# Phase C routed experts: PSUM banks for the token-tile transposes, and slot rows for unused tiles

A Trainium2 kernel in raw Bass, reviewed for correctness before it was run.

## The reference

~~~python
import numpy as np
import jax
import jax.numpy as jnp
def _softmax(x, axis=-1):
    return jax.nn.softmax(x, axis=axis)
def _gelu(x):
    return jax.nn.gelu(x, approximate=True)
def _silu(x):
    return jax.nn.silu(x)
def _sigmoid(x):
    return jax.nn.sigmoid(x)
def _layernorm(x, axis=-1, eps=1e-05):
    m = jnp.mean(x, axis=axis, keepdims=True)
    v = jnp.var(x, axis=axis, keepdims=True)
    return (x - m) / jnp.sqrt(v + eps)
def _scatter_add(tgt, idx, src, axis=0):
    return tgt.at[idx].add(src)
def _segment_sum(src, seg, n):
    return jax.ops.segment_sum(src, seg, n)
kernel_name = 'mk_decoder_postln_d1_seqx_r8_cb9560'
def setup_inputs(seed: int=0):
    np.random.seed(seed)
    _w = jnp.asarray
    def _rec_inputs():
        import jax
        import jax.numpy as jnp
        _rk = jax.random.key(seed)
        x = -0.0003929 + 0.9999 * jax.random.normal(jax.random.fold_in(_rk, 1), (32, 56, 256), jnp.float32)
        _lenS = 56 - jax.random.randint(jax.random.fold_in(_rk, 7), (32,), 0, max(1, 56 // 4) + 1, jnp.int32)
        _lenS2 = 1500 - jax.random.randint(jax.random.fold_in(_rk, 8), (32,), 0, max(1, 1500 // 4) + 1, jnp.int32)
        _ctx_1024P = jax.random.normal(jax.random.fold_in(_rk, 11), (32, 16, 128), jnp.float32)
        _ctx_1024c = jax.random.dirichlet(jax.random.fold_in(_rk, 511), 0.3 * jnp.ones((16,), jnp.float32), (32, 1500))
        _ctx_1024t = jnp.einsum('bsk,bkd->bsd', _ctx_1024c, _ctx_1024P)
        _ctx_1024t = _ctx_1024t * jax.lax.rsqrt(jnp.mean(jnp.square(_ctx_1024t)) + 1e-12) * 0.953939
        ctx_1024 = -0.000494167 + 1.00018 * (_ctx_1024t + 0.3 * jax.random.normal(jax.random.fold_in(_rk, 611), (32, 1500, 128), jnp.float32))
        _validS = jnp.arange(56)[None, :] < _lenS[:, None]
        _validS2 = jnp.arange(1500)[None, :] < _lenS2[:, None]
        _causal = jnp.tril(jnp.ones((56, 56), dtype=bool))
        mask_BxS2_bf1 = jnp.ones((32, 1500), dtype=bool)
        return (x, ctx_1024, mask_BxS2_bf1)
    x, ctx_1024, mask_BxS2_bf1 = _rec_inputs()
    def _L0_attn_setup():
        import jax, jax.numpy as jnp
        import numpy as np
        IN_FEATURES = 256
        HEAD_NUM = 64
        D = IN_FEATURES // HEAD_NUM
        SCALE = float(np.sqrt(D))
        key = jax.random.key(seed)
        ks = jax.random.split(key, 9)
        F = IN_FEATURES
        x = jax.random.normal(ks[0], (4, 128, F), dtype=jnp.float32)
        w = lambda k: jax.random.normal(k, (F, F), dtype=jnp.float32) * 0.02
        b = lambda k: jax.random.normal(k, (F,), dtype=jnp.float32) * 0.01
        return {'x': x, 'Wq': w(ks[1]), 'bq': b(ks[2]), 'Wk': w(ks[3]), 'bk': b(ks[4]), 'Wv': w(ks[5]), 'bv': b(ks[6]), 'Wo': w(ks[7]), 'bo': b(ks[8])}
    _L0_attn_all = _L0_attn_setup()
    _L0_attn_in = {k: v for k, v in _L0_attn_all.items() if k in ('Wq', 'bq', 'Wk', 'bk', 'Wv', 'bv', 'Wo', 'bo')}
    del _L0_attn_all
    def _L0_xattn_setup():
        import jax, jax.numpy as jnp
        import numpy as np
        N_HEADS = 16
        N_KV_HEADS = 8
        HEAD_DIM = 128
        D_TEXT = 256
        D_VISION = 128
        GROUPS = N_HEADS // N_KV_HEADS
        key = jax.random.key(seed)
        ks = jax.random.split(key, 6)
        B, T_text, T_vis = (4, 256, 72)
        text_hidden = jax.random.normal(ks[0], (B, T_text, D_TEXT), dtype=jnp.float32)
        vision_tokens = jax.random.normal(ks[1], (B, T_vis, D_VISION), dtype=jnp.float32)
        vision_mask = jnp.ones((B, T_vis), dtype=bool)
        s = 0.02
        Wq = jax.random.normal(ks[2], (D_TEXT, N_HEADS * HEAD_DIM), dtype=jnp.float32) * s
        Wk = jax.random.normal(ks[3], (D_VISION, N_KV_HEADS * HEAD_DIM), dtype=jnp.float32) * s
        Wv = jax.random.normal(ks[4], (D_VISION, N_KV_HEADS * HEAD_DIM), dtype=jnp.float32) * s
        Wo = jax.random.normal(ks[5], (N_HEADS * HEAD_DIM, D_TEXT), dtype=jnp.float32) * s
        return {'text_hidden': text_hidden, 'vision_tokens': vision_tokens, 'vision_mask': vision_mask, 'Wq': Wq, 'Wk': Wk, 'Wv': Wv, 'Wo': Wo}
    _L0_xattn_all = _L0_xattn_setup()
    _L0_xattn_in = {k: v for k, v in _L0_xattn_all.items() if k in ('Wq', 'Wk', 'Wv', 'Wo')}
    del _L0_xattn_all
    def _L0_ffn_setup():
        import jax, jax.numpy as jnp
        import numpy as np
        E = 8
        TOP_K = 2
        H = 256
        I_MOE = 176
        I_SH = 704
        B, S = (2, 256)
        def _moe_forward(hidden_states, router_weight, gate_up_proj, down_proj, sh_gate_w, sh_up_w, sh_down_w, shared_gate_w):
            b, s, h = hidden_states.shape
            x = hidden_states.reshape(-1, h)
            shared = jnp.einsum('ti,hi->th', jax.nn.silu(x @ sh_gate_w.T) * (x @ sh_up_w.T), sh_down_w)
            logits = x @ router_weight.T
            probs = jax.nn.softmax(logits.astype(jnp.float32), axis=-1)
            top_v, top_i = jax.lax.top_k(probs, TOP_K)
            top_v = top_v / top_v.sum(axis=-1, keepdims=True)
            combine = (jax.nn.one_hot(top_i, E, dtype=top_v.dtype) * top_v[..., None]).sum(axis=1)
            out = jnp.zeros_like(x)
            for e in range(E):
                gu = x @ gate_up_proj[e].T
                gate, up = (gu[:, :I_MOE], gu[:, I_MOE:])
                cur = jax.nn.silu(gate) * up @ down_proj[e].T
                out = out + cur * combine[:, e:e + 1]
            out = out + jax.nn.sigmoid(x @ shared_gate_w.T) * shared
            return out.reshape(b, s, h)
        key = jax.random.key(seed)
        ks = jax.random.split(key, 8)
        scale = 0.02
        return {'hidden_states': jax.random.normal(ks[0], (B, S, H), dtype=jnp.float32), 'router_weight': jax.random.normal(ks[1], (E, H), dtype=jnp.float32) * scale, 'gate_up_proj': jax.random.normal(ks[2], (E, 2 * I_MOE, H), dtype=jnp.float32) * scale, 'down_proj': jax.random.normal(ks[3], (E, H, I_MOE), dtype=jnp.float32) * scale, 'sh_gate_w': jax.random.normal(ks[4], (I_SH, H), dtype=jnp.float32) * scale, 'sh_up_w': jax.random.normal(ks[5], (I_SH, H), dtype=jnp.float32) * scale, 'sh_down_w': jax.random.normal(ks[6], (H, I_SH), dtype=jnp.float32) * scale, 'shared_gate_w': jax.random.normal(ks[7], (1, H), dtype=jnp.float32) * scale}
    _L0_ffn_all = _L0_ffn_setup()
    _L0_ffn_in = {k: v for k, v in _L0_ffn_all.items() if k in ('router_weight', 'gate_up_proj', 'down_proj', 'sh_gate_w', 'sh_up_w', 'sh_down_w', 'shared_gate_w')}
    del _L0_ffn_all
    return {'x': x, 'ctx_1024': ctx_1024, 'mask_BxS2_bf1': mask_BxS2_bf1, 'L0_attn_Wq': _L0_attn_in['Wq'], 'L0_attn_bq': _L0_attn_in['bq'], 'L0_attn_Wk': _L0_attn_in['Wk'], 'L0_attn_bk': _L0_attn_in['bk'], 'L0_attn_Wv': _L0_attn_in['Wv'], 'L0_attn_bv': _L0_attn_in['bv'], 'L0_attn_Wo': _L0_attn_in['Wo'], 'L0_attn_bo': _L0_attn_in['bo'], 'L0_xattn_Wq': _L0_xattn_in['Wq'], 'L0_xattn_Wk': _L0_xattn_in['Wk'], 'L0_xattn_Wv': _L0_xattn_in['Wv'], 'L0_xattn_Wo': _L0_xattn_in['Wo'], 'L0_ffn_router_weight': _L0_ffn_in['router_weight'], 'L0_ffn_gate_up_proj': _L0_ffn_in['gate_up_proj'], 'L0_ffn_down_proj': _L0_ffn_in['down_proj'], 'L0_ffn_sh_gate_w': _L0_ffn_in['sh_gate_w'], 'L0_ffn_sh_up_w': _L0_ffn_in['sh_up_w'], 'L0_ffn_sh_down_w': _L0_ffn_in['sh_down_w'], 'L0_ffn_shared_gate_w': _L0_ffn_in['shared_gate_w']}
def reference(x, ctx_1024, mask_BxS2_bf1, L0_attn_Wq, L0_attn_bq, L0_attn_Wk, L0_attn_bk, L0_attn_Wv, L0_attn_bv, L0_attn_Wo, L0_attn_bo, L0_xattn_Wq, L0_xattn_Wk, L0_xattn_Wv, L0_xattn_Wo, L0_ffn_router_weight, L0_ffn_gate_up_proj, L0_ffn_down_proj, L0_ffn_sh_gate_w, L0_ffn_sh_up_w, L0_ffn_sh_down_w, L0_ffn_shared_gate_w):
    import jax
    import jax.numpy as jnp
    def _L0_attn_ref(x, Wq, bq, Wk, bk, Wv, bv, Wo, bo):
        import jax, jax.numpy as jnp
        import numpy as np
        IN_FEATURES = 256
        HEAD_NUM = 64
        D = IN_FEATURES // HEAD_NUM
        SCALE = float(np.sqrt(D))
        B, S, F = x.shape
        d = D
        h = F // d
        q = x @ Wq + bq
        k = x @ Wk + bk
        v = x @ Wv + bv
        def to_heads(t):
            return t.reshape(B, S, d, h).transpose(0, 2, 1, 3)
        q, k, v = (to_heads(q), to_heads(k), to_heads(v))
        scores = jnp.einsum('bdsh,bdth->bdst', q, k) / SCALE
        weights = jax.nn.softmax(scores, axis=-1)
        feats = jnp.einsum('bdst,bdth->bdsh', weights, v)
        feats = feats.transpose(0, 2, 1, 3).reshape(B, S, F)
        return feats @ Wo + bo
    def _L0_xattn_ref(text_hidden, vision_tokens, vision_mask, Wq, Wk, Wv, Wo):
        import jax, jax.numpy as jnp
        import numpy as np
        N_HEADS = 16
        N_KV_HEADS = 8
        HEAD_DIM = 128
        D_TEXT = 256
        D_VISION = 128
        GROUPS = N_HEADS // N_KV_HEADS
        B, T_text, _ = text_hidden.shape
        T_vis = vision_tokens.shape[1]
        scale = jnp.float32(np.sqrt(HEAD_DIM))
        q = (text_hidden @ Wq).reshape(B, T_text, N_HEADS, HEAD_DIM).transpose(0, 2, 1, 3)
        k = (vision_tokens @ Wk).reshape(B, T_vis, N_KV_HEADS, HEAD_DIM).transpose(0, 2, 1, 3)
        v = (vision_tokens @ Wv).reshape(B, T_vis, N_KV_HEADS, HEAD_DIM).transpose(0, 2, 1, 3)
        k = jnp.repeat(k, GROUPS, axis=1)
        v = jnp.repeat(v, GROUPS, axis=1)
        scores = jnp.einsum('bhtd,bhsd->bhts', q, k) / scale
        mask = vision_mask[:, None, None, :]
        scores = jnp.where(mask, scores, -jnp.inf)
        attn = jax.nn.softmax(scores, axis=-1)
        attn = jnp.nan_to_num(attn, nan=0.0)
        out = jnp.einsum('bhts,bhsd->bhtd', attn, v)
        out = out.transpose(0, 2, 1, 3).reshape(B, T_text, N_HEADS * HEAD_DIM)
        return out @ Wo
    def _L0_ffn_ref(hidden_states, router_weight, gate_up_proj, down_proj, sh_gate_w, sh_up_w, sh_down_w, shared_gate_w):
        import jax, jax.numpy as jnp
        import numpy as np
        E = 8
        TOP_K = 2
        H = 256
        I_MOE = 176
        I_SH = 704
        B, S = (2, 256)
        def _moe_forward(hidden_states, router_weight, gate_up_proj, down_proj, sh_gate_w, sh_up_w, sh_down_w, shared_gate_w):
            b, s, h = hidden_states.shape
            x = hidden_states.reshape(-1, h)
            shared = jnp.einsum('ti,hi->th', jax.nn.silu(x @ sh_gate_w.T) * (x @ sh_up_w.T), sh_down_w)
            logits = x @ router_weight.T
            probs = jax.nn.softmax(logits.astype(jnp.float32), axis=-1)
            top_v, top_i = jax.lax.top_k(probs, TOP_K)
            top_v = top_v / top_v.sum(axis=-1, keepdims=True)
            combine = (jax.nn.one_hot(top_i, E, dtype=top_v.dtype) * top_v[..., None]).sum(axis=1)
            out = jnp.zeros_like(x)
            for e in range(E):
                gu = x @ gate_up_proj[e].T
                gate, up = (gu[:, :I_MOE], gu[:, I_MOE:])
                cur = jax.nn.silu(gate) * up @ down_proj[e].T
                out = out + cur * combine[:, e:e + 1]
            out = out + jax.nn.sigmoid(x @ shared_gate_w.T) * shared
            return out.reshape(b, s, h)
        return _moe_forward(hidden_states, router_weight, gate_up_proj, down_proj, sh_gate_w, sh_up_w, sh_down_w, shared_gate_w)
    x = _layernorm(x + _L0_attn_ref(x, L0_attn_Wq, L0_attn_bq, L0_attn_Wk, L0_attn_bk, L0_attn_Wv, L0_attn_bv, L0_attn_Wo, L0_attn_bo), axis=-1)
    x = _layernorm(x + _L0_xattn_ref(x, ctx_1024, mask_BxS2_bf1, L0_xattn_Wq, L0_xattn_Wk, L0_xattn_Wv, L0_xattn_Wo), axis=-1)
    x = _layernorm(x + _L0_ffn_ref(x, L0_ffn_router_weight, L0_ffn_gate_up_proj, L0_ffn_down_proj, L0_ffn_sh_gate_w, L0_ffn_sh_up_w, L0_ffn_sh_down_w, L0_ffn_shared_gate_w), axis=-1)
    return x
_drawn_inputs = setup_inputs
def setup_inputs(seed=0):
    import zlib
    import numpy as np
    out = dict(_drawn_inputs(seed))
    spreads = {}
    factors = {'L0_attn_Wq': 8.0,
     'L0_attn_bq': 8.0,
     'L0_attn_Wk': 8.0,
     'L0_attn_bk': 8.0,
     'L0_attn_Wv': 3.806,
     'L0_attn_bv': 8.0,
     'L0_attn_Wo': 3.662,
     'L0_attn_bo': 5.883,
     'L0_xattn_Wq': 8.0,
     'L0_xattn_Wk': 8.0,
     'L0_ffn_router_weight': 6.49,
     'L0_ffn_gate_up_proj': 5.668,
     'L0_ffn_down_proj': 5.681,
     'L0_ffn_sh_gate_w': 4.05,
     'L0_ffn_sh_up_w': 3.994,
     'L0_ffn_sh_down_w': 4.012,
     'L0_ffn_shared_gate_w': 8.0}
    for name, (base, spread) in spreads.items():
        noise = np.random.default_rng([zlib.crc32(name.encode()), seed]).standard_normal(out[name].shape)
        drawn = base * np.exp(spread * noise) if base else spread * noise
        out[name] = jnp.asarray(drawn.astype(out[name].dtype))
    for name, factor in factors.items():
        out[name] = (out[name] * factor).astype(out[name].dtype)
    return out
~~~

## The kernel before

This version failed with a data race:

~~~text
PsumBankConflict: PSUM bank conflict (core 0): Activation READ(c_turn) and the earlier PE WRITE(c_turn) both use PSUM bank 6, partitions 0-31, and nothing orders them: the earlier instruction is PE instruction #9099 and engine Activation is only synchronized with PE instructions through #9097. Two engines may not access one 2048-byte PSUM bank within the same 32-partition quadrant at the same time, reads included and whether or not their bytes overlap (here partitions 0-127 on PE and 0-127 on Activation): the bank is one single-ported RAM per partition and the hardware does not arbitrate. On trn2 the NEFF runs to completion and NRT reports TRAINIUM_NC_ERROR_TYPE_PSUM_COLLISION (NRT_EXEC_COMPLETED_WITH_ERR, code 1004), a colliding read can return corrupted data and a colliding Activation or DVE write is mostly dropped; measured for every pairing of a PE write, an Activation read or write and a DVE read or write in one block, clean across quadrants and across banks. Order the two with a semaphore wait, or put them on different banks. (neuron-cc's scheduler fences such pairs, in a pass concourse does not run; Tile serializes the accesses to each PSUM bank.)
Prior Instruction I-21866 :  PE Matmult out=[dt.float32@c_turn_set+384:[[512, 128], [1, 128]]] in=[dt.float32@c_ident_set:[[128, 128], [1, 128]], dt.float32@c_x_in_set+384:[[1024, 128], [1, 128]]] start_tensor_calc=True stop_tensor_calc=True is_transpose=True tile_size=(128, 128) tile_position=(0, 0)  update:S[c_x_turned]++1
[cut]
~~~

Parts that the change does not touch are left out, as marked.

~~~python
from contextlib import ExitStack
import numpy as np
import concourse.bass as bass
from concourse import mybir
ALU = mybir.AluOpType
ACT = mybir.ActivationFunctionType
AX = mybir.AxisListType
F32 = mybir.dt.float32
F32R = mybir.dt.float32r
I32 = mybir.dt.int32
BF16 = mybir.dt.bfloat16
U8 = mybir.dt.uint8
B, S, F = 32, 56, 256
KC = F // 128
PAIR = 2 * S
NPAIR = B // 2
TILES = 4
BLK = TILES * PAIR
NBLK = NPAIR // TILES
SA_HEADS, SA_D = 4, 64
SA_SCALE = 1.0 / np.sqrt(F // 64)
CTX, CD = 1500, 128
XH, XKV = 16, 8
X_SCALE = 1.0 / np.sqrt(128.0)
CH = 12
CK = CTX // CH
FILLS = 3
FW = CTX // FILLS
ROWS = XH * S
UNITS = (4, 3)
SLOTS = 4
WIDE = UNITS[0] * 128
EXPERTS, I_MOE, I_SH = 8, 176, 704
NR = EXPERTS + 1
IH = I_MOE // 2
SC = -(-I_SH // 128)
T = 128
NT = B * S // T
RT = (2 * B * S + EXPERTS * (T - 1)) // T
SHARED = ((0, 4), (4, 4), (12, 2), (8, 4))
AHEAD = 3
REGION = NT * T
DUMMY = EXPERTS * REGION
ZERO_ROWS = 8 * 128
SLOT_ROWS = (NPAIR - 1) * ZERO_ROWS
TABLE_AT = [0, NT, NT + EXPERTS * EXPERTS, NT + EXPERTS * EXPERTS + RT, NT + EXPERTS * EXPERTS + 2 * RT]
TABLE = TABLE_AT[-1]
EPS = 1e-5
BIG = 1e30
TOP_MIN = -1e25
RDEN_MAX = 2.0
def wait_apart(engine, held, *waits):
    for semaphore, count in waits[:-1]:
        engine.wait_ge(semaphore, count)
    semaphore, count = waits[-1]
    if not isinstance(count, int):
        with engine.register() as own:
            engine.reg_add(own, count - 1, 1)
# ... lines 59 to 62 left out
def norm_stats(dve, z, stats, mv, chain, count, done):
# ... lines 64 to 66 left out
    dve.wait_ge(chain, count + 2)
    return dve.tensor_scalar(mv[:, 1:2], mv[:, 1:2], EPS, None, ALU.add)
def phase_a(nc, D, M_hi, M_lo, q_in, cT_in):
    with ExitStack() as ctx:
        def sb(name, shape, dt=F32):
            return ctx.enter_context(nc.sbuf_tensor(name, shape, dt))
        def sem(name):
            return ctx.enter_context(nc.semaphore("a_" + name))
        bank = [ctx.enter_context(nc.psum_tensor(f"a_bank{j}", [128, 512], F32)) for j in range(8)]
# ... lines 76 to 94 left out
        xT = sb("a_xT", [128, KC, BLK])
        xT_hi = sb("a_xT_hi", [128, KC, BLK], F32R)
        xT_lo = sb("a_xT_lo", [128, KC, BLK], F32R)
        x = sb("a_x", [PAIR, TILES, F])
        xb = sb("a_xb", [PAIR, TILES, F])
# ... lines 100 to 116 left out
        A_HEADS = [slice(k, k + 4) for k in range(0, XH, 4)]
# ... lines 118 to 136 left out
        LOADS = 8
        FOLDS = XH
        QBANK = 6
        QH = XH // 2
        PARTS = len(q_stored)
        PH = XH // PARTS
# ... lines 143 to 149 left out
        def two_tiles(yT, k):
            return yT[:, :, k * 2 * PAIR:(k + 1) * 2 * PAIR]
        def take_head(engine, copy, j, h, past):
            if past >= 2 and h % PH < 2:
                engine.wait_ge(q_stored[h // PH], 16 * j)
            engine.wait_ge(q_done, XH * j + h + 1)
            copy(q_stage[:, :, h, :], bank[QBANK + h % 2][:, 0:BLK].rearrange("p (b q) -> p b q", q=S)).then_inc(
                q_taken[h % 2], 1)
        block = ctx.enter_context(nc.Block())
# ... lines 159 to 320 left out
        def _(act):
            act.wait_ge(saw_loaded, 48)
            act.copy(saw_hi[:], saw[:, 0:3]).then_inc(saw_split, 1)
            def fold_round(*folds):
                for n in folds:
                    act.wait_ge(folded, n + 1)
                    dst = (A_hi if n < FOLDS // 2 else M_hi)[:, 2 * (n % 8):2 * (n % 8) + 2, :]
                    act.copy(dst, bank[QBANK + n % 2][:].rearrange("p (a n) -> p a n", a=2)).then_inc(fold_taken, 1)
            act.wait_ge(loaded, 16 * LOADS)
            act.copy(own_q_r[:], own_q[:]).then_inc(bias_set, 1)
            act.copy(other_k_r[:], other_k[:]).then_inc(bias_set, 1)
            def block_act(i, past):
                def take(heads, folds):
# ... lines 334 to 357 left out
                for t in range(TILES):
                    act.wait_ge(eT_done, TILES * i + t + 1)
                    act.copy(eT[:, t, :], bank[4 + t % 2][0:PAIR, 0:SA_HEADS * PAIR]).then_inc(eT_taken, 1)
                    take((4 + t,) if t % 2 == 0 else (), (4 + t,))
                take((8, 10, 12, 14), range(8, FOLDS))
                for k in range(2):
                    act.wait_ge(y_turned, 2 * i + k + 1)
                    act.copy(two_tiles(yT_hi, k), turned(k)).then_inc(yT_hi_done, 1)
            every_block(act, block_act)
            for h in range(0, XH, 2):
# ... lines 368 to 444 left out
        def _(pool):
            pool.wait_ge(half_set, 1)
            def split_xT(i, first=False):
# ... lines 448 to 450 left out
                wait_apart(pool, (half_set, 1), *waits)
                pool.tensor_scalar(xT_hi[:], xT[:], 1.0, 0.0, ALU.mult, ALU.add).then_inc(xT_split, 1)
                pool.wait_ge(xT_split, 2 * i + 1)
                pool.tensor_tensor(xT_lo[:], xT[:], xT_hi[:].bitcast(F32), ALU.subtract).then_inc(xT_split, 1)
            def block_pool(i, first=False, last=False):
                if not first:
# ... lines 457 to 470 left out
def phase_b(nc, D, M_hi, M_lo, q_in, cT_in):
    with ExitStack() as ctx:
        def sb(name, shape, dt=F32):
            return ctx.enter_context(nc.sbuf_tensor("b_" + name, shape, dt))
        def sem(name):
            return ctx.enter_context(nc.semaphore("b_" + name))
        def ps(name):
            return ctx.enter_context(nc.psum_tensor("b_" + name, [128, 512], F32))
# ... lines 479 to 521 left out
        CONSTS = 1
        STEPS = SLOTS * CH
        TURN_LAG = CH + 3
        PV_LAG = TURN_LAG + 2
        RDEN_AT, STORE_AT, LOAD_AT = 3, 4, 11
        SCALE_AT, ROUND_AT = 4, 5
        PROJECT_AT, NORM_AT, NORM_OUT_AT = CH + 10, CH + 11, 2 * CH + 8
        OT_OPS = 2
        TAIL = PV_LAG + 3
# ... lines 531 to 533 left out
        PUNITS = unit0[SLOTS]
        PFILLS = FILLS * PUNITS
# ... lines 536 to 674 left out
        def _(act):
            def p_round(i, n, first):
                g, w = STEPS * i + n, 128 * units(n // CH)
                act.wait_ge(turned, g + 1)
                if not (first and n < 3):
                    act.wait_ge(pv_done, g - 2)
                act.copy(pT_hi[:, n % 3, 0:w], turn_bank[n % 3][0:CK, 0:w]).then_inc(hi_done, 1)
            def exps(i, slot, u):
                act.wait_ge(shift_done, PUNITS * i + unit0[slot] + u + 1)
# ... lines 684 to 697 left out
            def oT_round(i, slot):
                b = slot // 2
                act.wait_ge(oT_done, OT_OPS * (SLOTS * i + slot + 1))
                act.copy(oT_hi[:, :, b, :], oT[:, :, b, :]).then_inc(oT_hi_done, 1)
            def exp_step(i, n, first, last=False):
                if at := lagging(i, n, 1, first, last):
# ... lines 704 to 715 left out
            def pair_act(i, first=False):
                for n in range(STEPS):
                    lag_step(i, n, first)
                    exp_step(i, n, first)
            act.copy(q_hi[:, 0, :], q_in[:]).then_inc(q_split, 1)
            act.copy(cT_hi[:, 0, :], cT_in[:]).then_inc(cT_split, 1)
            pair_act(0, first=True)
            for i in range(1, NPAIR):
# ... lines 724 to 728 left out
        def _(dve):
# ... lines 730 to 759 left out
            def scale_out(i, slot, first):
# ... lines 761 to 773 left out
                dve.scalar_tensor_tensor(oT[:, whole[0]:whole[-1] + 1, b, :],
                                         rden_all[:, par, cols].rearrange("p (h q) -> p h q", q=S), RDEN_MAX,
                                         out_bank[par][:, cols].rearrange("p (h q) -> p h q", q=S),
                                         ALU.min, ALU.mult).then_inc(oT_done, 1)
                dve.scalar_tensor_tensor(oT[:, shared, b, q0:q0 + part.stop - part.start], rden_all[:, par, part], RDEN_MAX,
                                         out_bank[par][:, part], ALU.min, ALU.mult).then_inc(oT_done, 1)
            def norm(i):
                dve.wait_ge(proj_done, i + 1)
# ... lines 782 to 872 left out
def phase_c(nc, D):
    with ExitStack() as ctx:
        def sb(name, shape, dt=F32, keep=ctx):
            return keep.enter_context(nc.sbuf_tensor("c_" + name, shape, dt))
        def sem(name):
            return ctx.enter_context(nc.semaphore("c_" + name))
        def ps(name):
            return ctx.enter_context(nc.psum_tensor("c_" + name, [128, 512], F32))
        gate_bank = [ps(f"gate{j}") for j in range(2)]
        up_bank = [ps(f"up{j}") for j in range(2)]
        down_bank = [ps(f"down{j}") for j in range(2)]
        turn_bank, route_bank = ps("turn"), ps("route")
        W_IN, W_SLOTS = 2 * KC, 3
        w_hi = sb("w_hi", [128, SC, W_IN + 2, 128], F32R)
        w_lo = sb("w_lo", [128, SC, W_IN + 2, 128], F32R)
        e_hi = sb("e_hi", [128, KC, EXPERTS, 2 * I_MOE], F32R)
        e_lo = sb("e_lo", [128, KC, EXPERTS, 2 * I_MOE], F32R)
        ed_hi = sb("ed_hi", [IH, EXPERTS, 2, F], F32R)
        ed_lo = sb("ed_lo", [IH, EXPERTS, 2, F], F32R)
        w_route = sb("w_route", [128, KC, NR])
        ident = sb("ident", [128, 128])
        tri = sb("tri", [128, 128])
        ones = sb("ones", [128, 128])
        rank = sb("rank", [128, NT, EXPERTS])
        region = sb("region", [128, EXPERTS])
# ... lines 898 to 912 left out
        PAD = 8
# ... lines 914 to 920 left out
        first_tile = sb("first_tile", [1, EXPERTS])
        reached = sb("reached", [1, RT, EXPERTS])
        count_r = sb("count_r", [1, RT])
        first_r = sb("first_r", [1, RT])
        used = sb("used", [1, 1])
        row_f = sb("row_f", [1, RT])
        row = sb("row", [1, RT], I32)
        expert = sb("expert", [1, RT], I32)
        act_g = sb("act_g", [128, 2, 512])
        act_gu = sb("act_gu", [128, 2, 512])
        h_hi = sb("h_hi", [128, 2, 512], F32R)
        h_lo = sb("h_lo", [128, 2, 512], F32R)
        GATHERS = 2
# ... lines 934 to 936 left out
        X_DEEP, Y_DEEP = 4, 2
        x_in = sb("x_in", [128, X_DEEP, F])
        with ExitStack() as staging:
            w_in = sb("w_in", [128, W_SLOTS, 2 * KC * I_MOE + 2 * F], keep=staging)
        xT_hi = sb("xT_hi", [128, 2, KC, T], F32R)
        xT_lo = sb("xT_lo", [128, 2, KC, T], F32R)
        silu_r = sb("silu_r", [128, 2, I_MOE])
        h_r = sb("h_r", [128, 2, I_MOE])
# ... lines 945 to 957 left out
        x_loaded = [sem(f"x_loaded{k}") for k in range(X_DEEP)]
        x_turned, xT_hi_done, xT_lo_done = sem("x_turned"), sem("xT_hi_done"), sem("xT_lo_done")
        gu_r_done, silu_r_done, h_r_done = sem("gu_r_done"), sem("silu_r_done"), sem("h_r_done")
        h_turned, hT_hi_done, hT_lo_done = sem("h_turned"), sem("hT_hi_done"), sem("hT_lo_done")
# ... lines 962 to 966 left out
        CONSTS, TABLES = 3, 4
        SHIFTED, PICKED, PREFIXED, GATED, SLOTS_DONE, TABLE_DONE = 4, 16, 22, 27, 31, 47
        SHIFT_AT, EXP_AT, PICK_AT, GATE_AT, PLACES_AT, SLOTS_AT, TABLE_AT_STEP = 3, 4, (4, 5), 6, 6, 7, 8
        EXPERTS_AT, FIRST_EXPERTS = 3, 3
        COMBINE_AT = (0, 0, 1, 1, 2, 2)
        GROUPS = ((0, 4), (4, 4), (8, 2), (10, 2), (12, 2))
        PIECES = SC + EXPERTS
        STEPS = SC * len(SHARED)
        GA = SC * AHEAD
        ORDER = [n for first, count in SHARED for n in range(first, first + count)]
        LATER_AT = 2 * SC + 1
        def rows_of(c):
            return min(128, I_SH - 128 * c)
        def cols_of(b):
            first, count = SHARED[b]
# ... lines 982 to 999 left out
        def _(sp):
# ... lines 1001 to 1024 left out
            sp.dma_start(rank[:], D["rank"]).then_inc(tables_loaded, 16)
            sp.dma_start(tri[:], D["tri"]).then_inc(tables_loaded, 16)
            sp.dma_start(region[:], D["region"]).then_inc(tables_loaded, 16)
            sp.dma_start(table_c[:], D["table_c"]).then_inc(tables_loaded, 16)
            load_y2(2)
            load_piece(2)
            load_y2(3)
            for p in range(W_SLOTS, PIECES):
                load_piece(p)
            def load_x(s):
                if s >= X_DEEP:
                    sp.wait_ge(x_turned, s - X_DEEP + 1)
                at = sp.value_load(row[0:1, s:s + 1], min_val=0, max_val=DUMMY)
                sp.dma_start(x_in[:, s % X_DEEP, :], D["xs"][bass.ds(at, T), :]).then_inc(x_loaded[s % X_DEEP], 16)
            def store_out(s):
                sp.wait_ge(out_r_done, s + 1)
                at = sp.value_load(row[0:1, s:s + 1], min_val=0, max_val=DUMMY)
                sp.dma_start(D["ys"][bass.ds(at, T), :], out_r[:, s % Y_DEEP, :]).then_inc(out_r_stored[s % Y_DEEP], 16)
            sp.wait_ge(route_chain, TABLE_DONE)
            sp.wait_ge(z0_added, 1)
            for b in range(len(SHARED)):
                sp.wait_ge(scattered[b], 32 * SHARED[b][1])
            for s in range(X_DEEP):
                load_x(s)
            for s in range(RT):
                if s + X_DEEP < RT:
                    load_x(s + X_DEEP)
                store_out(s)
            for k, n in enumerate(ORDER):
# ... lines 1054 to 1057 left out
        def _(pe):
            def turn_y2(b, kc):
# ... lines 1060 to 1063 left out
                for t, n in enumerate(tiles(b)):
                    mm = pe.transpose(turn_bank[:, t * T:(t + 1) * T], y2[:, n, kc * 128:(kc + 1) * 128], ident[:])
                mm.then_inc(y2_turned, 1)
            def route(b):
                pe.wait_ge(y2T_done, KC * (b + 1))
                for t, n in enumerate(tiles(b)):
                    for kc in range(KC):
                        mm = pe.matmul(route_bank[:, n * NR:(n + 1) * NR], y2T[:, kc, t * T:(t + 1) * T],
                                       w_route[:, kc, :], start=(kc == 0), stop=(kc == KC - 1))
                mm.then_inc(route_done, 1)
            def count_places():
                pe.wait_ge(tables_loaded, 16 * TABLES)
                pe.wait_ge(route_chain, PREFIXED)
                chosen = NT * EXPERTS
                pe.matmul(route_bank[:, 0:chosen], tri[:], rest[:].rearrange("p t n -> p (t n)"), start=True, stop=False)
                pe.matmul(route_bank[:, 0:chosen], ones[:], before[0][:, PAD - 1:PAD - 1 + NT, :].rearrange("p t n -> p (t n)"),
                          start=False, stop=True)
                pe.matmul(route_bank[:, chosen:chosen + EXPERTS], ones[:], before[0][:, PAD + NT - 1, :],
                          start=True, stop=True).then_inc(ranked, 1)
            def hidden(g, up):
# ... lines 1084 to 1090 left out
                if GA <= g < GA + 2:
                    pe.wait_ge(*((h_r_done, RT), (hT_lo_done, RT))[up])
                for kc in range(KC):
                    if c == 0 and not up:
# ... lines 1095 to 1100 left out
            def down(g):
# ... lines 1102 to 1105 left out
                if g == GA:
                    pe.wait_ge(out_r_done, RT)
                pe.wait_ge(h_lo_done, g + 1)
                count = SHARED[b][1]
# ... lines 1110 to 1112 left out
                        mm = pe.matmul(down_bank[t // 2][:, (t % 2) * F:(t % 2 + 1) * F],
                                       a[0:m, g % 2, t * T:(t + 1) * T], w[0:m, c, W_IN:, :],
                                       start=(c == 0 and t % 2 == 0 and n == 0),
                                       stop=(c == SC - 1 and t % 2 == 1 and n == len(terms) - 1), skip_group_check=True)
                mm.then_inc(down_done, 1)
            def turn_x(s):
                pe.wait_ge(x_loaded[s % X_DEEP], 16 * (s // X_DEEP + 1))
                if s < 2:
                    pe.wait_ge(y2T_lo_done, KC * len(SHARED))
                else:
                    pe.wait_ge(xT_lo_done, s - 1)
                for kc in range(KC):
                    mm = pe.transpose(turn_bank[:, (s % 2) * F + kc * T:(s % 2) * F + (kc + 1) * T],
                                      x_in[:, s % X_DEEP, kc * 128:(kc + 1) * 128], ident[:])
                mm.then_inc(x_turned, 1)
            def hidden_r(s):
                if s == 0:
                    pe.wait_ge(w_split, 2 * PIECES)
                    pe.wait_ge(route_chain, TABLE_DONE)
                if s < 2:
                    pe.wait_ge(silu_done, GA)
                else:
                    pe.wait_ge(h_r_done, s - 1)
                e = pe.value_load(expert[0:1, s:s + 1], min_val=0, max_val=EXPERTS - 1)
                pe.wait_ge(xT_lo_done, s + 1)
                for kc in range(KC):
                    terms = ((xT_hi, e_hi), (xT_hi, e_lo), (xT_lo, e_hi))
                    for n, (x, w) in enumerate(terms):
                        mm = pe.matmul(gate_bank[s % 2][:, 0:2 * I_MOE], x[:, s % 2, kc, :],
# ... lines 1142 to 1172 left out
            for g in range(GA):
                ahead = g + 1 if g + 1 < len(SHARED) else None
                hidden(g, 0)
                if ahead:
# ... lines 1177 to 1188 left out
            experts = {}
            for s in range(RT):
                if s + 1 < RT:
                    turn_x(s + 1)
                experts[s] = hidden_r(s)
                if s >= 1:
                    turn_h(s - 1)
                if s >= 2:
                    down_r(s - 2, experts[s - 2])
            turn_h(RT - 1)
            down_r(RT - 2, experts[RT - 2])
            hidden(GA, 0)
            down_r(RT - 1, experts[RT - 1])
            hidden(GA, 1)
            for g in range(GA + 1, STEPS):
# ... lines 1204 to 1208 left out
        def _(act):
            def copy_y2T(b, kc):
# ... lines 1211 to 1213 left out
                act.wait_ge(y2_turned, KC * b + kc + 1)
                act.copy(y2T[:, kc, 0:w], turn_bank[:, 0:w]).then_inc(y2T_done, 1)
                act.copy(y2T_hi[:, kc, cols_of(b)], turn_bank[:, 0:w]).then_inc(y2T_hi_done, 1)
            def round_expert(p):
                act.wait_ge(w_loaded[p % W_SLOTS], 32 * (p // W_SLOTS + 1))
                for src, hi, lo in parts_of(p):
                    act.copy(hi, src).then_inc(e_hi_done, 1)
            def router_exp():
                act.wait_ge(route_chain, SHIFTED)
# ... lines 1223 to 1230 left out
            def round_h(g):
                b, m = g // SC, rows_of(g % SC)
                w = SHARED[b][1] * T
                if g >= 2:
                    act.wait_ge(down_done, g - 1)
                act.wait_ge(gu_done, g + 1)
                act.copy(h_hi[0:m, g % 2, 0:w], act_gu[0:m, g % 2, 0:w]).then_inc(h_hi_done, 1)
            def round_xT(s):
                if s >= 2:
                    act.wait_ge(gu_r_done, s - 1)
                elif s == 0:
                    act.wait_ge(w_split, 2 * PIECES)
                act.wait_ge(x_turned, s + 1)
                act.copy(xT_hi[:, s % 2].rearrange("p a n -> p (a n)"), turn_bank[:, (s % 2) * F:(s % 2 + 1) * F]).then_inc(xT_hi_done, 1)
            def silu_tile(s):
                act.wait_ge(gu_r_done, s + 1)
                if s >= 2:
                    act.wait_ge(h_r_done, s - 1)
                act.activation(silu_r[:, s % 2, :], gate_bank[s % 2][:, 0:I_MOE], ACT.Silu).then_inc(silu_r_done, 1)
            def round_hT(s):
                if s >= 2:
                    act.wait_ge(down_r_done, s - 1)
                act.wait_ge(h_turned, s + 1)
                act.copy(hT_hi[:, s % 2].rearrange("p a n -> p (a n)"), up_bank[s % 2][0:IH, 0:2 * T]).then_inc(hT_hi_done, 1)
            def take_out(s):
                if s >= Y_DEEP:
                    act.wait_ge(out_r_stored[s % Y_DEEP], 16 * (s // Y_DEEP))
                act.wait_ge(down_r_done, s + 1)
                act.copy(out_r[:, s % Y_DEEP, :], down_bank[s % 2][:, 0:F]).then_inc(out_r_done, 1)
            for kc in range(KC):
                copy_y2T(0, kc)
# ... lines 1262 to 1271 left out
            round_xT(0)
            for s in range(RT + 2):
                if s + 1 < RT:
                    round_xT(s + 1)
                if s < RT:
                    silu_tile(s)
                if 1 <= s <= RT:
                    round_hT(s - 1)
                if s >= 2:
# ... lines 1281 to 1285 left out
        def _(dve):
# ... lines 1287 to 1295 left out
            dve.memset(half[:], -0.5).then_inc(const_set, 1)
            dve.memset(ones[:], 1.0).then_inc(const_set, 1)
            for k in range(2):
                dve.memset(before[k][:], 0.0).then_inc(const_set, 1)
            dve.wait_ge(const_set, 4)
            def y2T_rest(b, kc):
                w = SHARED[b][1] * T
                dve.wait_ge(y2T_hi_done, KC * b + kc + 1)
                dve.tensor_tensor(y2T_lo[:, kc, cols_of(b)], turn_bank[:, 0:w], y2T_hi[:, kc, cols_of(b)].bitcast(F32),
                                  ALU.subtract).then_inc(y2T_lo_done, 1)
            def shifted_logits():
                dve.wait_ge(route_done, len(SHARED))
                link(dve.tensor_copy(logit[:], route_bank[:, 0:NT * NR].rearrange("p (t n) -> p t n", t=NT)))
                link(dve.tensor_reduce(best[:, 0, :], logits, AX.X, ALU.max))
                link(dve.tensor_scalar(logit[:, :, EXPERTS:NR], logit[:, :, EXPERTS:NR], -1.0, None, ALU.mult))
                link(dve.tensor_tensor(logits, logits, wide(best[:, 0, :]), ALU.subtract))
                assert done == SHIFTED
            def pick_largest(k):
# ... lines 1314 to 1322 left out
                if k == 0:
                    link(dve.tensor_scalar(rest[:], pick[:, 0], -2.0, None, ALU.mult))
                    link(dve.tensor_tensor(rest[:], rest[:], exps, ALU.add))
            def count_before():
# ... lines 1327 to 1333 left out
            def weights():
                link(dve.tensor_tensor(total[:], best[:, 0, :], best[:, 1, :], ALU.add))
                link(dve.reciprocal(total[:], total[:]))
                link(dve.tensor_tensor(weight[:], best[:], total[:].unsqueeze(1).to_broadcast([128, 2, NT]), ALU.mult))
                link(dve.tensor_scalar(ex[:, :, EXPERTS:NR], ex[:, :, EXPERTS:NR], 1.0, None, ALU.add))
                link(dve.reciprocal(sgate[:].unsqueeze(2), ex[:, :, EXPERTS:NR]))
                assert done == GATED
            def slots():
                dve.wait_ge(ranked, 1)
                link(dve.tensor_tensor(place[:], route_bank[:, 0:NT * EXPERTS].rearrange("p (t n) -> p t n", t=NT),
                                       region[:].unsqueeze(1).to_broadcast([128, NT, EXPERTS]), ALU.add))
                link(dve.tensor_tensor(pick[:], pick[:], place[:].unsqueeze(1).to_broadcast([128, 2, NT, EXPERTS]), ALU.mult))
                link(dve.tensor_reduce(slot_f[:], pick[:], AX.X, ALU.add))
                link(dve.tensor_copy(slot[:], slot_f[:]))
                assert done == SLOTS_DONE
            def tile_table():
                c = table_c[0:1]
                limits, lower, at, base = (c[:, TABLE_AT[k]:TABLE_AT[k + 1]] for k in range(4))
                link(dve.tensor_copy(held[:], route_bank[0:1, NT * EXPERTS:(NT + 1) * EXPERTS]))
                link(dve.tensor_tensor(over[:], held[:].unsqueeze(2).to_broadcast([1, EXPERTS, NT]),
                                       limits.unsqueeze(1).to_broadcast([1, EXPERTS, NT]), ALU.is_gt))
                link(dve.tensor_reduce(tiles_of[:], over[:], AX.X, ALU.add))
                link(dve.tensor_tensor(over[:, :, 0:EXPERTS], tiles_of[:].unsqueeze(1).to_broadcast([1, EXPERTS, EXPERTS]),
                                       lower.rearrange("p (a n) -> p a n", a=EXPERTS), ALU.mult))
                link(dve.tensor_reduce(first_tile[:], over[:, :, 0:EXPERTS], AX.X, ALU.add))
                link(dve.tensor_tensor(reached[:], at.unsqueeze(2).to_broadcast([1, RT, EXPERTS]),
                                       first_tile[:].unsqueeze(1).to_broadcast([1, RT, EXPERTS]), ALU.is_ge))
                link(dve.tensor_reduce(count_r[:], reached[:], AX.X, ALU.add))
                link(dve.tensor_tensor(reached[:], reached[:], first_tile[:].unsqueeze(1).to_broadcast([1, RT, EXPERTS]), ALU.mult))
                link(dve.tensor_reduce(first_r[:], reached[:], AX.X, ALU.max))
                link(dve.tensor_tensor(used[:], first_tile[:, EXPERTS - 1:], tiles_of[:, EXPERTS - 1:], ALU.add))
                link(dve.scalar_tensor_tensor(row_f[:], first_r[:], -float(T), base, ALU.mult, ALU.add))
                link(dve.scalar_tensor_tensor(row_f[:], count_r[:], float(REGION), row_f[:], ALU.mult, ALU.add))
                link(dve.tensor_scalar(first_r[:], at, used[:], float(SLOT_ROWS), ALU.is_ge, ALU.mult))
                link(dve.tensor_tensor(row_f[:], row_f[:], first_r[:], ALU.add))
                link(dve.tensor_scalar(row[:], row_f[:], float(DUMMY), None, ALU.min))
                link(dve.tensor_scalar(expert[:], count_r[:], -1.0, None, ALU.add))
                assert done == TABLE_DONE
            def gated(g):
                b, m = g // SC, rows_of(g % SC)
                w = SHARED[b][1] * T
                dve.wait_ge(silu_done, g + 1)
                dve.wait_ge(up_done, g + 1)
                dve.tensor_tensor(act_gu[0:m, g % 2, 0:w], up_bank[g % 2][0:m, 0:w], act_g[0:m, g % 2, 0:w], ALU.mult).then_inc(gu_done, 1)
            def h_rest(g):
                b, m = g // SC, rows_of(g % SC)
                w = SHARED[b][1] * T
                dve.wait_ge(h_hi_done, g + 1)
                dve.tensor_tensor(h_lo[0:m, g % 2, 0:w], act_gu[0:m, g % 2, 0:w], h_hi[0:m, g % 2, 0:w].bitcast(F32),
                                  ALU.subtract).then_inc(h_lo_done, 1)
            def evacuate(b):
# ... lines 1385 to 1387 left out
                for t, n in enumerate(tiles(b)):
                    out = down_bank[t // 2][:, (t % 2) * F:(t % 2 + 1) * F]
                    if b:
                        dve.scalar_tensor_tensor(y2[:, n, :], out, sgate[:, n:n + 1], y2[:, n, :], ALU.mult, ALU.add).then_inc(z_done, 1)
                    else:
                        dve.tensor_scalar(x_in[:, t, :], out, sgate[:, n:n + 1], None, ALU.mult).then_inc(z_done, 1)
            def add_first():
                dve.wait_ge(scattered[0], 32 * SHARED[0][1])
                dve.wait_ge(z_done, evacuated(1))
                dve.tensor_tensor(y2[:, 0:X_DEEP, :], y2[:, 0:X_DEEP, :], x_in[:], ALU.add).then_inc(z0_added, 1)
            def x_rest(s):
                dve.wait_ge(xT_hi_done, s + 1)
                dve.tensor_tensor(xT_lo[:, s % 2].rearrange("p a n -> p (a n)"), turn_bank[:, (s % 2) * F:(s % 2 + 1) * F],
                                  xT_hi[:, s % 2].rearrange("p a n -> p (a n)").bitcast(F32), ALU.subtract).then_inc(xT_lo_done, 1)
            def h_tile(s):
                dve.wait_ge(silu_r_done, s + 1)
                if s >= 2:
                    dve.wait_ge(h_turned, s - 1)
                dve.tensor_tensor(h_r[:, s % 2, :], gate_bank[s % 2][:, I_MOE:2 * I_MOE], silu_r[:, s % 2, :], ALU.mult).then_inc(h_r_done, 1)
            def hT_rest(s):
                dve.wait_ge(hT_hi_done, s + 1)
                dve.tensor_tensor(hT_lo[:, s % 2].rearrange("p a n -> p (a n)"), up_bank[s % 2][0:IH, 0:2 * T],
                                  hT_hi[:, s % 2].rearrange("p a n -> p (a n)").bitcast(F32), ALU.subtract).then_inc(hT_lo_done, 1)
            def combine(k):
                n = ORDER[k]
# ... lines 1413 to 1447 left out
            x_rest(0)
            for s in range(RT + 1):
                if s + 1 < RT:
                    x_rest(s + 1)
                if s < RT:
                    h_tile(s)
                if s >= 1:
# ... lines 1455 to 1475 left out
        def _(pool):
# ... lines 1477 to 1487 left out
            def scatter(b):
                if b == 0:
                    pool.wait_ge(route_chain, SLOTS_DONE)
                for n in tiles(b):
                    for j in range(2):
                        pool.indirect_dma_start(out=D["xs"], out_offset=bass.IndirectOffsetOnAxis(ap=slot[:, j, n:n + 1], axis=0),
                                                in_=y2[:, n, :], in_offset=None).then_inc(scattered[b], 16)
            def gather(k):
                n = ORDER[k]
                if k >= GATHERS:
                    pool.wait_ge(added, 2 * (k - GATHERS + 1))
                for j in range(2):
                    pool.indirect_dma_start(out=both[:, k % GATHERS, j, :], out_offset=None, in_=D["ys"],
                                            in_offset=bass.IndirectOffsetOnAxis(ap=slot[:, j, n:n + 1], axis=0)).then_inc(
                                                gathered[k % GATHERS], 16)
# ... lines 1503 to 1516 left out
            for k in range(Y_DEEP):
                pool.wait_ge(out_r_stored[k], 16 * len(range(k, RT, Y_DEEP)))
            for k in range(NT):
                gather(k)
# ... lines 1521 to 1524 left out
def decoder_layer(nc, D):
    with ExitStack() as ctx:
        M_hi = ctx.enter_context(nc.sbuf_tensor("M_hi", [128, XH, F], F32R))
        M_lo = ctx.enter_context(nc.sbuf_tensor("M_lo", [128, XH, F], F32R))
        q_in = ctx.enter_context(nc.sbuf_tensor("q_in", [128, ROWS], F32))
        cT_in = ctx.enter_context(nc.sbuf_tensor("cT_in", [128, CTX], F32))
# ... lines 1531 to 1533 left out
def layouts(x, ctx_1024, mask_BxS2_bf1, L0_attn_Wq, L0_attn_bq, L0_attn_Wk, L0_attn_bk, L0_attn_Wv, L0_attn_bv,
# ... lines 1535 to 1537 left out
    def rows(w):
        return w.reshape(KC, 128, -1).transpose(1, 0, 2)
    tokens = x.reshape(NPAIR, PAIR, F)
    experts = L0_ffn_gate_up_proj.transpose(0, 2, 1).reshape(EXPERTS, KC, 128, 2 * I_MOE).transpose(0, 2, 1, 3)
    down = L0_ffn_down_proj.transpose(0, 2, 1).reshape(EXPERTS, 2, IH, F).transpose(0, 2, 1, 3)
    return {
        "x": tokens.transpose(1, 0, 2),
        "xT": rows(x.reshape(B * S, F).T),
        "ctx": ctx_1024.reshape(B, CK, CH * CD),
        "ctxT": ctx_1024.reshape(B, CK, CH, CD).transpose(0, 3, 2, 1).reshape(B, CD, CTX),
        "mask": mask_BxS2_bf1.view(np.uint8).reshape(B, CK, CH).transpose(0, 2, 1).reshape(B, CTX),
        "wq": rows(L0_attn_Wq), "wk": rows(L0_attn_Wk), "wv": rows(L0_attn_Wv), "wo": rows(L0_attn_Wo),
        "bq": L0_attn_bq.reshape(KC, 128).T, "bk": L0_attn_bk.reshape(KC, 128).T,
        "bv": L0_attn_bv, "bo": L0_attn_bo,
        "xwqT": L0_xattn_Wq.reshape(F, XH, 128).transpose(2, 1, 0),
        "xwkT": L0_xattn_Wk.reshape(CD, XKV, 128).transpose(2, 1, 0),
        "xwvT": L0_xattn_Wv.reshape(CD, XKV, 128).transpose(2, 1, 0),
        "xwo": L0_xattn_Wo.reshape(XH, 128, F).transpose(1, 0, 2),
        "sh_hidden": np.concatenate([rows(L0_ffn_sh_gate_w.T), rows(L0_ffn_sh_up_w.T)], axis=1), "sh_down": L0_ffn_sh_down_w.T,
        "moe_hidden": experts.reshape(EXPERTS, 128, KC * 2 * I_MOE), "moe_down": down.reshape(EXPERTS, IH, 2 * F),
        "route_w": rows(L0_ffn_router_weight.T), "route_sh": rows(L0_ffn_shared_gate_w.T),
    }
def constants():
    f = np.float32
    own_q = np.zeros((2, PAIR), f)
    own_q[0, :S] = own_q[1, S:] = 1
    other_k = np.zeros((2, SA_HEADS, PAIR), f)
    other_k[0, :, S:] = other_k[1, :, :S] = -BIG
    rank = np.broadcast_to(np.arange(EXPERTS, 0, -1, dtype=f), (128, NT, EXPERTS))
    at = np.arange(RT, dtype=f)
    table = np.concatenate([T * np.arange(NT, dtype=f), np.tril(np.ones((EXPERTS, EXPERTS), f), -1).reshape(-1), at, T * at - REGION])
    return {"ident": np.eye(128, dtype=f), "own_q": own_q, "other_k": other_k.reshape(2, -1), "rank": rank,
            "tri": np.triu(np.ones((128, 128), f), 1), "region": np.broadcast_to(REGION * np.arange(EXPERTS, dtype=f), (128, EXPERTS)),
            "table_c": table[None, :]}
def kernel(**inputs):
    import concourse.bacc as bacc
    from concourse.bass_utils import run_bass_kernel_spmd
    nc = bacc.Bacc("TRN2", target_bir_lowering=False, num_devices=1)
    arrays, D = {}, {}
    for name, a in {**layouts(**{k: np.asarray(v) for k, v in inputs.items()}), **constants()}.items():
        a = np.ascontiguousarray(a)
        arrays["in_" + name] = a
        D[name] = nc.dram_tensor("in_" + name, a.shape, mybir.dt.from_np(a.dtype), kind="ExternalInput").ap()
    D["y1"] = nc.dram_tensor("y1_store", (PAIR, NPAIR, F), F32, kind="Internal").ap()
    D["q"] = nc.dram_tensor("q_store", (128, B, ROWS), F32, kind="Internal").ap()
    D["rden"] = nc.dram_tensor("rden_store", (NPAIR, SLOTS, WIDE), F32, kind="Internal").ap()
    D["y2"] = nc.dram_tensor("y2_store", (B * S, F), F32, kind="Internal").ap()
    D["xs"] = nc.dram_tensor("slot_in_store", (SLOT_ROWS, F), F32, kind="Internal").ap()
    D["ys"] = nc.dram_tensor("slot_out_store", (SLOT_ROWS, F), F32, kind="Internal").ap()
    D["out"] = nc.dram_tensor("out", (B * S, F), F32, kind="ExternalOutput").ap()
    decoder_layer(nc, D)
    r = run_bass_kernel_spmd(nc, [arrays], core_ids=[0])
    return r.results[0]["out"].reshape(B, S, F)
~~~

## The change

The routed-expert loop transposes each gathered 128-token tile on the PE, then ACT and DVE split it into high and low parts. The change gives even and odd tiles separate PSUM banks, reusing the router's bank for the odd ones, so that the PE can turn tile s+1 while ACT and DVE read tile s. It also gives every unused tile of the static 35-tile schedule its own 128 spare rows through a fifth section of the constant table. Two unused tiles then never store to the same DRAM rows.

~~~diff
--- before.py
+++ after.py
@@ -42,9 +42,10 @@
 REGION = NT * T
 DUMMY = EXPERTS * REGION
 ZERO_ROWS = 8 * 128
 SLOT_ROWS = (NPAIR - 1) * ZERO_ROWS
-TABLE_AT = [0, NT, NT + EXPERTS * EXPERTS, NT + EXPERTS * EXPERTS + RT, NT + EXPERTS * EXPERTS + 2 * RT]
+LEAST = 2 * B * S // T
+TABLE_AT = [0, NT] + [NT + EXPERTS * EXPERTS + k * RT for k in range(4)]
 TABLE = TABLE_AT[-1]
 EPS = 1e-5
 BIG = 1e30
 TOP_MIN = -1e25
@@ -881,8 +882,9 @@
         gate_bank = [ps(f"gate{j}") for j in range(2)]
         up_bank = [ps(f"up{j}") for j in range(2)]
         down_bank = [ps(f"down{j}") for j in range(2)]
         turn_bank, route_bank = ps("turn"), ps("route")
+        x_bank = [turn_bank, route_bank]
         W_IN, W_SLOTS = 2 * KC, 3
         w_hi = sb("w_hi", [128, SC, W_IN + 2, 128], F32R)
         w_lo = sb("w_lo", [128, SC, W_IN + 2, 128], F32R)
         e_hi = sb("e_hi", [128, KC, EXPERTS, 2 * I_MOE], F32R)
@@ -1033,13 +1035,13 @@
                 load_piece(p)
             def load_x(s):
                 if s >= X_DEEP:
                     sp.wait_ge(x_turned, s - X_DEEP + 1)
-                at = sp.value_load(row[0:1, s:s + 1], min_val=0, max_val=DUMMY)
+                at = sp.value_load(row[0:1, s:s + 1], min_val=0, max_val=SLOT_ROWS - T)
                 sp.dma_start(x_in[:, s % X_DEEP, :], D["xs"][bass.ds(at, T), :]).then_inc(x_loaded[s % X_DEEP], 16)
             def store_out(s):
                 sp.wait_ge(out_r_done, s + 1)
-                at = sp.value_load(row[0:1, s:s + 1], min_val=0, max_val=DUMMY)
+                at = sp.value_load(row[0:1, s:s + 1], min_val=0, max_val=SLOT_ROWS - T)
                 sp.dma_start(D["ys"][bass.ds(at, T), :], out_r[:, s % Y_DEEP, :]).then_inc(out_r_stored[s % Y_DEEP], 16)
             sp.wait_ge(route_chain, TABLE_DONE)
             sp.wait_ge(z0_added, 1)
             for b in range(len(SHARED)):
@@ -1121,9 +1123,9 @@
                     pe.wait_ge(y2T_lo_done, KC * len(SHARED))
                 else:
                     pe.wait_ge(xT_lo_done, s - 1)
                 for kc in range(KC):
-                    mm = pe.transpose(turn_bank[:, (s % 2) * F + kc * T:(s % 2) * F + (kc + 1) * T],
+                    mm = pe.transpose(x_bank[s % 2][:, kc * T:(kc + 1) * T],
                                       x_in[:, s % X_DEEP, kc * 128:(kc + 1) * 128], ident[:])
                 mm.then_inc(x_turned, 1)
             def hidden_r(s):
                 if s == 0:
@@ -1240,9 +1242,9 @@
                     act.wait_ge(gu_r_done, s - 1)
                 elif s == 0:
                     act.wait_ge(w_split, 2 * PIECES)
                 act.wait_ge(x_turned, s + 1)
-                act.copy(xT_hi[:, s % 2].rearrange("p a n -> p (a n)"), turn_bank[:, (s % 2) * F:(s % 2 + 1) * F]).then_inc(xT_hi_done, 1)
+                act.copy(xT_hi[:, s % 2].rearrange("p a n -> p (a n)"), x_bank[s % 2][:, 0:F]).then_inc(xT_hi_done, 1)
             def silu_tile(s):
                 act.wait_ge(gu_r_done, s + 1)
                 if s >= 2:
                     act.wait_ge(h_r_done, s - 1)
@@ -1347,9 +1349,9 @@
                 link(dve.tensor_copy(slot[:], slot_f[:]))
                 assert done == SLOTS_DONE
             def tile_table():
                 c = table_c[0:1]
-                limits, lower, at, base = (c[:, TABLE_AT[k]:TABLE_AT[k + 1]] for k in range(4))
+                limits, lower, at, base, spare = (c[:, TABLE_AT[k]:TABLE_AT[k + 1]] for k in range(5))
                 link(dve.tensor_copy(held[:], route_bank[0:1, NT * EXPERTS:(NT + 1) * EXPERTS]))
                 link(dve.tensor_tensor(over[:], held[:].unsqueeze(2).to_broadcast([1, EXPERTS, NT]),
                                        limits.unsqueeze(1).to_broadcast([1, EXPERTS, NT]), ALU.is_gt))
                 link(dve.tensor_reduce(tiles_of[:], over[:], AX.X, ALU.add))
@@ -1365,9 +1367,9 @@
                 link(dve.scalar_tensor_tensor(row_f[:], first_r[:], -float(T), base, ALU.mult, ALU.add))
                 link(dve.scalar_tensor_tensor(row_f[:], count_r[:], float(REGION), row_f[:], ALU.mult, ALU.add))
                 link(dve.tensor_scalar(first_r[:], at, used[:], float(SLOT_ROWS), ALU.is_ge, ALU.mult))
                 link(dve.tensor_tensor(row_f[:], row_f[:], first_r[:], ALU.add))
-                link(dve.tensor_scalar(row[:], row_f[:], float(DUMMY), None, ALU.min))
+                link(dve.tensor_tensor(row[:], row_f[:], spare, ALU.min))
                 link(dve.tensor_scalar(expert[:], count_r[:], -1.0, None, ALU.add))
                 assert done == TABLE_DONE
             def gated(g):
                 b, m = g // SC, rows_of(g % SC)
@@ -1396,9 +1398,9 @@
                 dve.wait_ge(z_done, evacuated(1))
                 dve.tensor_tensor(y2[:, 0:X_DEEP, :], y2[:, 0:X_DEEP, :], x_in[:], ALU.add).then_inc(z0_added, 1)
             def x_rest(s):
                 dve.wait_ge(xT_hi_done, s + 1)
-                dve.tensor_tensor(xT_lo[:, s % 2].rearrange("p a n -> p (a n)"), turn_bank[:, (s % 2) * F:(s % 2 + 1) * F],
+                dve.tensor_tensor(xT_lo[:, s % 2].rearrange("p a n -> p (a n)"), x_bank[s % 2][:, 0:F],
                                   xT_hi[:, s % 2].rearrange("p a n -> p (a n)").bitcast(F32), ALU.subtract).then_inc(xT_lo_done, 1)
             def h_tile(s):
                 dve.wait_ge(silu_r_done, s + 1)
                 if s >= 2:
@@ -1564,9 +1566,10 @@
     other_k = np.zeros((2, SA_HEADS, PAIR), f)
     other_k[0, :, S:] = other_k[1, :, :S] = -BIG
     rank = np.broadcast_to(np.arange(EXPERTS, 0, -1, dtype=f), (128, NT, EXPERTS))
     at = np.arange(RT, dtype=f)
-    table = np.concatenate([T * np.arange(NT, dtype=f), np.tril(np.ones((EXPERTS, EXPERTS), f), -1).reshape(-1), at, T * at - REGION])
+    table = np.concatenate([T * np.arange(NT, dtype=f), np.tril(np.ones((EXPERTS, EXPERTS), f), -1).reshape(-1), at, T * at - REGION,
+                            DUMMY + T * np.maximum(at - LEAST, 0)])
     return {"ident": np.eye(128, dtype=f), "own_q": own_q, "other_k": other_k.reshape(2, -1), "rank": rank,
             "tri": np.triu(np.ones((128, 128), f), 1), "region": np.broadcast_to(REGION * np.arange(EXPERTS, dtype=f), (128, EXPERTS)),
             "table_c": table[None, :]}
 def kernel(**inputs):
~~~

## The check

The check is the build for the chip, then a run in the instruction-level simulator with its race detector on. The run must end, and the outputs must be finite and agree with the reference within bounds. The ways it can end:

A. it passes
B. a data race: two accesses to the same memory (SBUF, PSUM or DRAM) that nothing orders, a PSUM bank conflict among them
C. a semaphore race: a wait that different increments can meet, or an increment or clear that is not ordered with a wait and can change what the wait sees
D. deadlock or hang: instructions wait on each other for ever, whether the build finds the cycle, the simulator stops, or the run times out
E. NaN or inf turns up in an output or on the way
F. wrong values: finite, but they differ from the reference by more than the check allows
G. a read of memory that was never written or still holds another tile's data, or an access out of bounds
H. the build refuses the kernel: no space, an operand or instruction that the hardware rules do not allow, or a check of the builder such as low-precision accumulation
I. the chip stops the program with an error

## The review, before the run

**Turn banks.** The old failure was ACT reading half of `c_turn` while the PE wrote the other half for tile 1. Tiles s and s+1 now use `x_bank[0]` and `x_bank[1]`, which are two whole banks.
- Reuse happens at s+2, where `turn_x` waits `xT_lo_done, s - 1`. For tile s+2 that is s+1, so `x_rest(s)` has finished.
- `x_rest(s)` itself waits `xT_hi_done, s + 1`, so ACT's read is finished too. ACT and DVE never read one bank together.
- PE writer, ACT reader and DVE reader all use the same `x_bank[s % 2]` and columns 0:256.

**`route_bank` taken over by tile 1.** Its last old reader is the `held` copy on DVE in `tile_table`.
- `turn_x(1)` has no direct wait on `route_chain`, and `hidden_r(0)`'s wait comes later in PE order.
- `turn_x(1)` does wait `x_loaded[1]`. SP issues that load only after `sp.wait_ge(route_chain, TABLE_DONE)`.
- If `TABLE_AT_STEP = 8` places the table at shared step 8, the PE's `h_lo_done` waits for later steps order it a second time.
- For tile 0, `y2T_lo_done, KC * len(SHARED)` closes the last readers of `turn_bank`.

**Table arithmetic.** NT=14, RT=35 and LEAST=28.
- `TABLE_AT` is [0,14,78,113,148,183]. The concatenation is 14+64+35+35+35=183, and five slices need six bounds.
- Used tiles number at least 3584/128=28 and at most 35.
- A used tile has a row below DUMMY=14336, so the minimum keeps it.
- An unused tile has 15360 added, so the minimum selects `spare`. Since its s is at least 28, spare rows are distinct.
- The last start is 14336+6·128=15104, ending at 15232 of 15360 rows. The new `max_val` of 15232 is in bounds.
- `tile_table` still has 16 links, and 31+16=47.
- All values are exact in fp32 before the int32 write, and both inputs sit on partition 0.

**DRAM.** Stores s and s+1 may overlap in flight. They now touch different rows in every case. `SLOT_ROWS` is 15 blocks of `ZERO_ROWS`, which suggests that phase B zeroes all of `xs`, spare rows included; that code is cut. Gathers read `ys` only after both `out_r_stored` totals (18 and 17 stores), and only rows of used tiles.

**Other loop buffers.**
- `gate_bank[s%2]`: reuse waits `h_r_done, s - 1`, after the ACT and DVE reads.
- `silu_r`, `h_r`, `hT_hi` and `out_r` each have a two-back wait on their consumer.
- `xT_hi` waits `gu_r_done, s - 1`; `xT_lo` inherits that through `xT_hi_done`.
- `xT_hi` and its neighbours lie over `w_in`; ACT waits `w_split, 2 * PIECES` first.
- `x_in`: four slots, with reload after `x_turned`.

**Deadlock.** PE order is turn(s+1), hidden(s), turn_h(s-1), down(s-2). ACT and DVE run in matching order. SP's `load_x(s+4)` follows `store_out(s-1)`, which needs only PE trip s+1, while the PE needs the tile in trip s+3. The loop keeps moving.

**Return to shared work.** `hidden(GA)` waits `h_r_done` and `hT_lo_done` at RT, and `down(GA)` waits `out_r_done` at RT.

**Space.** `table_c` grows by 140 bytes per partition. Visible phase C tiles come to roughly 154 KB of about 208 KiB, so a refusal is unlikely though not excluded. No PSUM tensor is added.

**Least trust.** The bodies of `turn_h` and `down_r` are cut. The earlier run stopped at tile 0's `round_xT`, so the register-indexed expert matmuls had not run. A missing wait on `up_bank` or `down_bank` there, or a wrong value, would first show now. The visible consumers supply the needed semaphores, and those buffers already use whole alternating banks.

A 0.68, B 0.13, C 0.03, D 0.03, E 0.01, F 0.06, G 0.02, H 0.03, I 0.01

Forecast: A

## The result

The version passed the check.

## Why

**The turn banks.** The earlier run decides this place. Its tool message names an Activation READ(c_turn) and a PE WRITE(c_turn) on "PSUM bank 6" that nothing orders.

The write goes to `c_turn_set+384`, and 384 = 1·256 + 1·128. In the old code that is `s % 2 = 1`, `kc = 1`. The source offset 384 in `x_in` gives `s % X_DEEP = 1`.

Activation was synchronized through #9097 and the write is #9099. From `turn_x(2)` on, the loop puts a `hidden_r` with all its matmuls between one `turn_x` and the next. A gap of two therefore fits only tile 1 turned directly after tile 0, with ACT still reading tile 0.

The old semaphore counts were right for two separate buffers, but the two halves shared one bank. Now `x_bank[s % 2]` makes them two banks, and the same waits suffice:

- `turn_x(s)` waits `xT_lo_done, s - 1`, so `x_rest(s-2)` has finished with that bank.
- `x_rest` waits `xT_hi_done, s + 1`, so ACT's read comes before DVE's.

A slip in one of the three users would have broken it. With `x_rest` left on `turn_bank[:, (s % 2) * F:...]`, odd tiles would have had their low parts computed from the wrong bytes (not run).

**The router's bank reused.** The last visible router read of `route_bank` is the `held` copy in `tile_table`, the first link after `SLOTS_DONE` = 31. `turn_x(1)` waits on `x_loaded[1]`. SP issues that load after `sp.wait_ge(route_chain, TABLE_DONE)`, which is 47. If SP waited for 31 only, that wait would no longer put the `held` copy before tile 1's transpose, nor the write of `row` before SP's read of it; SP's next wait, on `z0_added` from DVE, might still do so, but where DVE calls `add_first` is cut (not run).

**Spare rows.** RT = 4600 // 128 = 35 and LEAST = 28.

- In the old code every unused tile had row DUMMY = 14336.
- `take_out(s)` waits `out_r_stored[s % Y_DEEP]`, which orders store s after store s−2 and not after store s−1. Two neighbouring unused tiles could thus have had stores to the same `ys` rows in flight (not run).
- An unused tile now has at least 12544 + 15360 before the minimum, so `spare` wins.
- A used tile has at most 7·1792 + 13·128 = 14208, so its own row wins.
- Unused tiles have s ≥ 28, so their spare rows are distinct, from 14336 to 15104. The last ends at 15232, within 15360.
- `max_val=SLOT_ROWS - T` = 15232 covers every start. With the old `max_val=DUMMY`, tiles 29 to 34 would have exceeded their declared range when unused (not run).

**Table layout.** `TABLE_AT` is [0, 14, 78, 113, 148, 183], and the five pieces in `constants()` have 14 + 64 + 35 + 35 + 35 = 183 entries in the same order. `tile_table` keeps 16 links, so `assert done == TABLE_DONE` holds at 47.

**What is not settled.** No run shown here has the bank change without the spare rows, so it is not shown that the old DUMMY stores would have been reported. How many tiles were unused in the checked run is not shown. The bodies of `turn_h` and `down_r`, and the filling of `xs`, are left out above. The pass is the only evidence for them.

## On a chip

The Trainium skill's PSUM page says that the chip neither arbitrates nor stalls on a bank conflict. By the visible code, semaphores order the tile turns on each bank whatever the timing. Whether the float32r high and low products round on a chip as they do in the simulator is shown by nothing here.

## The review in hindsight

The forecast was right. The deciding step was to treat a whole bank as the unit of conflict and then follow one bank through two trips: `turn_x(s+2)` waits for `x_rest(s)`, which waits for `round_xT(s)`. The second was finding the order for the borrowed `route_bank` through SP's load rather than on the PE itself.

The spare-row arithmetic was done with real bounds at both ends and held.

One statement was given without its proof: "The earlier run stopped at tile 0's `round_xT`". The message names no trip. It follows from offset 384 in both operands and the gap from #9097 to #9099, and should have been counted out. The space estimate was left open, which was fair, as many allocations are not printed above.

## What to carry to other kernels

When a double buffer lies in PSUM, check that its two halves are in different banks. Semaphore counts that are right for two buffers can still let accesses conflict when both halves share one bank and quadrant, as the earlier run shows.

When a bank is borrowed from an earlier stage, find that stage's last reader on each engine and the wait that puts each before the first new write. Such a wait may stand on a third engine, such as the queue that loads the operand.
